# A change to a kernel

A Trainium2 kernel in raw Bass. Each change is traced through the code before it is run; then its result is given, and at the end why.

## The inputs

The reference program's inputs, by name, type and shape:

~~~text
x: float32 [16, 128, 1024]
ctx_4096: float32 [16, 128, 1024]
L0_xattn_Wq: float32 [512, 128]
L0_xattn_Wk: float32 [512, 128]
L0_xattn_Wv: float32 [512, 128]
L0_xattn_Wo: float32 [128, 512]
L0_xattn_bo: float32 [128]
L0_xattn_g: float32 [1, 128, 1]
L0_ffn_qweight: int32 [512, 1024]
L0_ffn_scales: float32 [1024, 1]
L0_ffn_zeros: float32 [1024, 1]
L0_ffn_bias: float32 [1024]
~~~

## The kernel

This version passes the check below. Parts that the changes do not touch are left out, as marked.

~~~python
from contextlib import ExitStack
import numpy as np
import concourse.bass as bass
from concourse import mybir
F32 = mybir.dt.float32
F32R = mybir.dt.float32r
F16 = mybir.dt.float16
BF16 = mybir.dt.bfloat16
I32 = mybir.dt.int32
ALU = mybir.AluOpType
ACT = mybir.ActivationFunctionType
AX_X = mybir.AxisListType.X
P = 128
# ... lines 14 to 26 left out
def build(nc, x, ctx_in, wq, wk, wv, wo, bo, g, qweight, scales, zeros, bias, out):
    NB, DIM, N = x.shape
# ... lines 29 to 32 left out
    TC = N // P
# ... lines 34 to 39 left out
    with ExitStack() as ctx:
        def sb(name, shape, dt=F32):
            return ctx.enter_context(nc.sbuf_tensor(name, shape, dt))
        def psum(name, shape):
            return ctx.enter_context(nc.psum_tensor(name, shape, F32))
        def sem(name):
            return ctx.enter_context(nc.semaphore(name))
# ... lines 47 to 50 left out
        neg_half = sb("neg_half", [P, TC])
        eps_col = sb("eps_col", [P, 1])
        minus_col = sb("minus_col", [P, 1])
# ... lines 54 to 67 left out
        x_in = [sb(f"x_in{s}", [P, N]) for s in range(2)]
        c_in = [sb(f"c_in{s}", [P, N]) for s in range(2)]
        x_res = sb("x_res", [P, N])
        xn = sb("xn", [P, N])
        xn_hi = [sb(f"xn_hi{s}", [P, N], F16) for s in range(2)]
# ... lines 73 to 86 left out
        g_undo = sb("g_undo", [P, 1])
        gs_undo = sb("gs_undo", [P, 1])
        stats1 = sb("stats1", [P, 2, 6])
# ... lines 90 to 95 stand in the diff
        q_sum = sb("q_sum", [P, QR, HEADS])
        q_rec = sb("q_rec", [P, QR, HEADS])
        q_range = sb("q_range", [P, 2 * HEADS])
# ... lines 99 to 116 left out
        og = sb("og", [P, N])
# ... lines 118 to 120 left out
        x2 = sb("x2", [P, N])
# ... lines 122 to 124 left out
        rstd2 = sb("rstd2", [P, 1])
        nm2 = sb("nm2", [P, 1])
        nmr2 = sb("nmr2", [P, 1])
        rs2 = sb("rs2", [P, 1])
        x2n = og[:].rearrange("p (t r) -> p t r", t=2)
# ... lines 130 to 135 left out
        x2n_hi, x2n_lo = (spare[:].bitcast(F16)[:, h * N:(h + 1) * N] for h in range(2))
# ... lines 137 to 140 left out
        q_packed = [t[:].bitcast(I32) for t in (og, sq, spare, x2)]
# ... lines 142 to 181 left out
        x_loaded = [sem(f"x_loaded{s}") for s in range(2)]
        c_loaded = [sem(f"c_loaded{s}") for s in range(2)]
        xres_loaded = sem("xres_loaded")
# ... lines 185 to 192 stand in the diff
        chi_done = sem("chi_done")
        clo_done = sem("clo_done")
# ... lines 195 to 246 left out
        x2n_done = sem("x2n_done")
        rows_split = sem("rows_split")
        ident16_done = sem("ident16_done")
        rs_steps = sem("rs_steps")
# ... lines 251 to 259 left out
        x2hi_done = sem("x2hi_done")
# ... lines 261 to 264 left out
        def begun(value):
            return value > 0
        def loads(b, s):
            return 8 * (b - s) + 16
# ... lines 269 to 279 left out
        x2_next, x2_last, y_last = x_in[(NB - 2) % 2], xn, spare
# ... lines 281 to 283 left out
        def _(sp):
# ... lines 285 to 299 left out
            for k, src in enumerate((scales.rearrange("(t p) a -> t (p a)", p=P),
                                     zeros.rearrange("(t p) a -> t (p a)", p=P),
                                     bias.rearrange("(t p) -> t p", p=P))):
# ... lines 303 to 315 left out
            def turn_q(b, p, name):
                tok, turned, done, turned_sem = ((q_tok_hi, q_hi, qhi_done, qhi_turned) if name == "hi" else
# ... lines 318 to 321 left out
                elif name == "lo":
# ... lines 323 to 325 left out
            def turn_k(b, j, name):
                tok, turned, done, turned_sem = ((k_hi, k_t_hi, khi_done, khi_turned) if name == "hi" else
                                                 (k_lo, k_t_lo, klo_done, klo_turned))
                sp.wait_ge(done, TURNED * b + j + 1)
                if b > 0:
                    sp.wait_ge(m_ready, b)
                sp.dma_start_transpose(turned[:, :, j * P:(j + 1) * P], tok[j][:]).then_inc(turned_sem, 16)
            def iteration(i, s, do_a, do_c, do_f):
                a, c, f = i, i - 1, i - 2
                if i == NB:
                    turn_q(END, 3, "hi")
                    turn_q(END, 3, "lo")
                    for turned, tok, done, turned_sem in ((x2_hi, x2n_hi, x2hi_done, x2hi_turned),
# ... lines 339 to 347 left out
                if i == NB + 1:
                    for h in range(2):
                        sp.wait_ge(y_done, 2 * END + h + 1)
                        sp.dma_start(halves(out[END])[h], halves(y_last)[h]).then_inc(y_stored, 16)
# ... lines 352 to 359 stand in the diff
                        sp.wait_ge(w_converted, 2 * RC)
# ... lines 361 to 368 stand in the diff
                    turn_k(a, 1, "lo")
                if do_c:
                    turn_q(c, 3, "hi")
                    turn_q(c, 2, "lo")
                    turn_q(c, 3, "lo")
                if do_a:
# ... lines 375 to 378 left out
                    for p in range(2):
                        turn_q(a, p, "hi")
                        turn_q(a, p, "lo")
                if do_f and i != END:
                    sp.wait_ge(y_done, 2 * (f + 1))
                    sp.dma_start(out[f], y[:]).then_inc(y_stored, 16)
                if i == END:
                    turn_q(a, 2, "hi")
                    turn_q(a, 2, "lo")
            for i in range(FIRST, LAST):
                iteration(i, i % 2, 0 <= i < NB, 0 <= i - 1 < NB, 0 <= i - 2 < NB)
            sp.wait_ge(y_stored, 16 * (NB + 1))
        @block.gpsimd
        def _(pool):
            nc.gpsimd.memset(ident[:], 0.0).then_inc(consts_made, 1)
            nc.gpsimd.memset(ones[:], 1.0).then_inc(consts_made, 1)
            nc.gpsimd.memset(neg_half[:], -0.5).then_inc(consts_made, 1)
            nc.gpsimd.memset(eps_col[:], LN_EPS).then_inc(consts_made, 1)
            nc.gpsimd.memset(minus_col[:], -1.0).then_inc(consts_made, 1)
# ... lines 398 to 405 left out
            def iteration(i, s, do_n, do_a, do_c, do_f):
                n, a, c, f = i + 1, i, i - 1, i - 2
                def scale_q(b, p):
# ... lines 409 to 411 left out
                    nc.gpsimd.tensor_tensor(rec, rec, q_range[:], ALU.mult).then_inc(qfit_done, 1)
                    pool.wait_ge(qfit_done, 4 * b + p + 1)
                    nc.gpsimd.tensor_tensor(pair, pair, rec.unsqueeze(2).to_broadcast([P, 2 * HEADS, DH]),
                                            ALU.mult).then_inc(qs_done, 1)
                def low_c():
                    pool.wait_ge(chi_done, n + 1)
                    nc.gpsimd.tensor_tensor(c_lo[:], c_in[1 - s][:], c_hi[:].bitcast(F32),
# ... lines 419 to 427 stand in the diff
                        pool.wait_ge(qlo_turned[p - 2], 16 * (b + 1))
                    elif begun(16 * b):
                        pool.wait_ge(qlo_turned[p + 2], 16 * b)
                    nc.gpsimd.tensor_tensor(q_tok_lo[p % 2][:], q_exp[:, 2 * p:2 * p + 2, :].rearrange("p t d -> p (t d)"),
                                            q_tok_hi[p % 2][:], ALU.subtract).then_inc(qlo_done, 1)
                def low_k(b, j):
                    pool.wait_ge(khi_done, TURNED * b + j + 1)
                    if begun(b):
                        pool.wait_ge(klo_turned, 16 * TURNED * b)
# ... lines 437 to 442 stand in the diff
                def add_x2(h):
                    pool.wait_ge(att_done, 2 * c + h + 1)
                    if h == 0:
# ... lines 446 to 448 left out
                        else:
                            pool.wait_ge(x2n_done, c)
                    nc.gpsimd.tensor_tensor(halves(x2)[h], halves(og)[h], halves(x_res)[h], ALU.add).then_inc(x2_done, 1)
                def fit_norm():
                    pool.wait_ge(n2_moved, c + 1)
                    nc.gpsimd.tensor_tensor(rn[:], n2[:], neg_half[:], ALU.pow).then_inc(rn_done, 1)
                def split_rows():
                    both = rows_in[:, 1:3, :]
                    pool.wait_ge(rows_split, 1)
                    nc.gpsimd.tensor_tensor(both, both, row_parts[:, :, 0, :], ALU.subtract).then_inc(rows_split, 1)
                    pool.wait_ge(rows_split, 3)
                    nc.gpsimd.tensor_tensor(row_parts[:, :, 2, :], both, row_parts[:, :, 1, :],
                                            ALU.subtract).then_inc(rows_split, 1)
                def add_y(h):
                    pool.wait_ge(ymul_done, 2 * f + h + 1)
                    nc.gpsimd.tensor_tensor(halves(y)[h], halves(y)[h], halves(x2)[h], ALU.add).then_inc(y_done, 1)
                def fit_x2(b):
                    pool.wait_ge(stats2_done, b + 1)
                    if begun(b):
                        pool.wait_ge(x2n_done, b)
                    nc.gpsimd.tensor_tensor(ve2[:], mv2[:, 1:2], eps_col[:], ALU.add).then_inc(rstd2_steps, 1)
                    nc.gpsimd.tensor_tensor(nm2[:], mv2[:, 0:1], minus_col[:], ALU.mult).then_inc(rstd2_steps, 1)
                    pool.wait_ge(rstd2_steps, 4 * b + 1)
                    nc.gpsimd.tensor_tensor(rstd2[:], ve2[:], neg_half[:, 0:1], ALU.pow).then_inc(rstd2_steps, 1)
                    pool.wait_ge(rstd2_steps, 4 * b + 3)
                    nc.gpsimd.tensor_tensor(nmr2[:], nm2[:], rstd2[:], ALU.mult).then_inc(rstd2_steps, 1)
                if i == NB:
# ... lines 476 to 478 left out
                    nc.gpsimd.tensor_tensor(halves(y)[1], halves(y)[1], halves(x2)[1], ALU.add).then_inc(y_done, 1)
                    for h in range(HALVES):
                        part = slice(4 * h, 4 * h + 4)
                        pool.wait_ge(n2_moved, NB + h)
                        nc.gpsimd.tensor_tensor(rn[:, part], n2[:, part], neg_half[:, part], ALU.pow).then_inc(rn_done, 1)
                    fit_x2(END)
                    return
                if i == NB + 1:
                    return
                if i == FIRST:
                    fit_x()
                    low_c()
# ... lines 491 to 500 stand in the diff
                low_k(a, 1)
                if do_c:
# ... lines 503 to 510 left out
                if do_f:
# ... lines 512 to 514 left out
                if do_f and i != END:
# ... lines 516 to 518 left out
                if do_c and i != END:
                    fit_norm()
                low_q(a, 1)
                if i == END:
                    fit_norm()
                    scale_q(a, 2)
# ... lines 525 to 535 stand in the diff
            def set_up():
                act.wait_ge(wt_ready, 1)
                nc.scalar.activation(wk_hi[:], ps_ta[:], ACT.Copy).then_inc(whi_done, 1)
            def move_vo():
                act.wait_ge(vo_ready, 1)
                for q in range(2):
                    nc.scalar.activation(vo[:].rearrange("p (k q o) -> p q k o", q=2, o=P)[:, q],
                                         ps_o[q][:].rearrange("p (k o) -> p k o", k=HC), ACT.Copy).then_inc(vo_moved, 1)
            def convert_nibble(m, high):
                act.wait_ge(nibble_done, 2 * m + high + 1)
                nc.scalar.activation(w_int[:, high, m], nibble_of(m, high), ACT.Copy).then_inc(w_converted, 1)
            def iteration(i, s, do_n, do_a, do_c, do_f):
                n, a, c, f = i + 1, i, i - 1, i - 2
                def exp_k(b, sums, j):
                    act.wait_ge(kmax_done, 4 * b + j + 1)
                    bias = k_nmax[:, j:j + 1]
                    if j < TURNED:
                        if begun(b):
                            act.wait_ge(kexp_done, 4 * (b - 1) + j + 1)
                        nc.scalar.activation(k_bias[:, j:j + 1], bias, ACT.Identity,
                                             bias=k_lift[:]).then_inc(kbias_done, 1)
                        act.wait_ge(kbias_done, TURNED * b + j + 1)
                        bias = k_bias[:, j:j + 1]
# ... lines 559 to 564 left out
                    nc.scalar.activation(k_exp[:, j % 2, :], ps_k[:], ACT.Exp, bias=bias,
                                         accum_out=k_sum[:, sums, j:j + 1]).then_inc(kexp_done, 1)
                def high_k(b, j):
                    act.wait_ge(kexp_done, 4 * b + j + 1)
                    if begun(b):
                        act.wait_ge(khi_turned, 16 * TURNED * b)
                        act.wait_ge(klo_done, TURNED * (b - 1) + j + 1)
                    nc.scalar.activation(k_hi[j][:], k_exp[:, j, :], ACT.Copy).then_inc(khi_done, 1)
                def high_c():
                    act.wait_ge(c_loaded[1 - s], loads(n, 1 - s))
                    if begun(8 * n):
                        act.wait_ge(k_ready, 8 * n)
                    nc.scalar.activation(c_hi[:], c_in[1 - s][:], ACT.Copy).then_inc(chi_done, 1)
                def move_rs():
                    act.wait_ge(rs_ready, f + 1)
                    if begun(2 * f):
                        act.wait_ge(y_ready, 2 * f)
                    nc.scalar.activation(rs_t[:], ps_o[1][:, 0:P], ACT.Copy).then_inc(rs_moved, 1)
                def part_rows(part):
# ... lines 584 to 586 left out
                    nc.scalar.activation(row_parts[:, :, part, :], rows_in[:, 1:3, :], ACT.Copy).then_inc(rows_split, 1)
                def load_ahead():
                    if i == 1:
                        act.wait_ge(rows_placed, 16 * 12)
                    if do_c:
                        if begun(c):
                            act.wait_ge(x2_done, 2 * c)
# ... lines 594 to 609 stand in the diff
                def high_q(b, p):
                    act.wait_ge(qs_done, 4 * b + p + 1)
                    if p >= 2:
                        act.wait_ge(qhi_turned[p - 2], 16 * (b + 1))
                        act.wait_ge(qlo_done, 4 * b + p - 1)
                    elif begun(16 * b):
                        act.wait_ge(qhi_turned[p + 2], 16 * b)
                        act.wait_ge(qlo_done, 4 * b + p - 1)
                    nc.scalar.activation(q_tok_hi[p % 2][:], q_exp[:, 2 * p:2 * p + 2, :].rearrange("p t d -> p (t d)"),
                                         ACT.Copy).then_inc(qhi_done, 1)
                def move_tk(k):
                    t0, fc = 4 * (k % 2), k // 2
                    act.wait_ge(tk_ready, TK * a + k + 1)
                    if k == 0 and begun(a):
                        act.wait_ge(m_ready, a)
                    nc.scalar.activation(k_t[:, t0:t0 + 4, fc * P:(fc + 1) * P],
                                         (ps_ta, ps_tb)[k % 2][:].rearrange("p (t c) -> p t c", t=4),
                                         ACT.Copy).then_inc(tk_moved, 1)
                def move_tc(h):
# ... lines 629 to 631 left out
                    if h == 0 and begun(n - 1):
                        act.wait_ge(m_ready, n - 1)
                    nc.scalar.activation(c_t_hi[1 - s][:, 4 * h:4 * h + 4, :], turned, ACT.Identity,
                                         scale=c_fit[:]).then_inc(cthi_done, 1)
                    nc.scalar.activation(c_t[1 - s][:, 4 * h:4 * h + 4, :], turned, ACT.Identity,
                                         scale=c_fit[:]).then_inc(tc_moved, 1)
                def move_m(b):
                    act.wait_ge(m_ready, b + 1)
                    if begun(b):
# ... lines 641 to 644 left out
                    nc.scalar.activation(m_t[:], ps_m[:], ACT.Identity, scale=g_fit[:]).then_inc(m_moved, 1)
                def square(h):
# ... lines 647 to 650 left out
                    if h == 0 and begun(c):
# ... lines 652 to 654 left out
                    nc.scalar.activation(halves(sq)[h], ps_o[h][:], ACT.Square, bias=bo_col[:],
                                         scale=g_undo[:]).then_inc(sq_done, 1)
                def weigh(h):
                    if do_f and h == 0:
                        act.wait_ge(x2lo_done, f + 1)
                    nc.scalar.activation(halves(og)[h], ps_o[h][:], ACT.Identity, bias=bogs_col[:],
                                         scale=gs_undo[:]).then_inc(og_done, 1)
                def squares(h):
# ... lines 663 to 668 stand in the diff
                    act.wait_ge(rs_steps, 4 * b + 1)
                    nc.scalar.activation(rs_rest[:], rs_parts[:, 0, 0:1], ACT.Identity, bias=total[:],
                                         scale=-1.0).then_inc(rs_steps, 1)
                    act.wait_ge(rs_steps, 4 * b + 2)
                    nc.scalar.activation(rs_parts[:, 0:3, 1], rs_rest[:].to_broadcast([P, 3]),
                                         ACT.Copy).then_inc(rs_steps, 1)
# ... lines 675 to 698 stand in the diff
                                         ACT.Copy).then_inc(wot_moved, 1)
                    act.wait_ge(wfit_steps, 3)
                    nc.scalar.activation(wq_hi[:], ps_q[:], ACT.Identity, scale=w_fit[:]).then_inc(whi_done, 1)
# ... lines 702 to 706 left out
                    high_k(n, 0)
                    return
                if i == NB:
                    move_m(c)
# ... lines 711 to 718 stand in the diff
                    weigh(1)
                    split_rs(f, rs2)
                    act.wait_ge(rs_ready, f + 1)
                    act.wait_ge(y_ready, 2 * f)
                    nc.scalar.activation(rs_t[:], ps_ta[:, 0:P], ACT.Copy).then_inc(rs_moved, 1)
                    return
                if i == NB + 1:
                    act.wait_ge(rstd2_steps, 4 * NB)
                    for h in range(HALVES):
                        nc.scalar.activation(x2n[:, h, :], x2_last[:].rearrange("p (r t) -> p t r", t=2)[:, h, :],
                                             ACT.Identity, bias=nmr2[:], scale=rstd2[:],
                                             accum_out=rs2_part[:, h:h + 1]).then_inc(x2n_done, 1)
                    act.wait_ge(y_ready, 2 * f)
                    for h in range(HALVES):
                        act.wait_ge(tx_ready, h + 1)
                        nc.scalar.activation(x2_hi[:, 4 * h:4 * h + 4, :],
                                             ps_o[h][:].rearrange("p (t c) -> p t c", t=4),
                                             ACT.Copy).then_inc(txhi_done, 1)
                    act.wait_ge(x2n_done, NB + 1)
                    nc.scalar.activation(rs2[:], rs2_part[:, 0:1], ACT.Identity,
                                         bias=rs2_part[:, 1:2]).then_inc(rs2_added, 1)
                    act.wait_ge(rs2_added, 1)
                    split_rs(f, rs2)
                    act.wait_ge(rs_ready, f + 1)
                    nc.scalar.activation(rs_t[:], ps_ta[:, 0:P], ACT.Copy).then_inc(rs_moved, 1)
                    return
                if i == 0:
# ... lines 746 to 748 left out
                    high_k(a, 1)
# ... lines 750 to 772 left out
                    exp_q(6)
                    high_q(a, 1)
# ... lines 775 to 780 stand in the diff
                    move_tc(0)
                    exp_k(n, 1 - s, 1)
                    move_tc(1)
# ... lines 784 to 795 stand in the diff
                    split_rs(f, rs2)
                exp_q(1)
# ... lines 798 to 801 left out
                if do_f:
# ... lines 803 to 813 left out
                if do_c:
                    squares(1)
                load_ahead()
# ... lines 817 to 824 stand in the diff
                if do_n:
                    move_tc(1)
# ... lines 827 to 832 left out
        def _(dve):
            def low_wk():
                dve.wait_ge(whi_done, 1)
                nc.vector.tensor_tensor(wk_lo[:], ps_ta[:], wk_hi[:].bitcast(F32), ALU.subtract).then_inc(wlo_done, 1)
            def low_wq():
                dve.wait_ge(whi_done, 2)
                nc.vector.scalar_tensor_tensor(out=wq_lo[:], in0=ps_q[:], scalar=w_fit[:], in1=wq_hi[:], op0=ALU.mult,
                                               op1=ALU.subtract).then_inc(wlo_done, 1)
            def set_up_rows():
                dve.wait_ge(rows_loaded, 48)
                scale, zero = rows_in[:, 0, :], rows_in[:, 1, :]
                nc.vector.reciprocal(inv_scale, scale).then_inc(zero_steps, 1)
                dve.wait_ge(zero_steps, 1)
                nc.vector.tensor_tensor(zero, zero, inv_scale, ALU.mult).then_inc(zero_steps, 1)
                dve.wait_ge(zero_steps, 2)
                nc.vector.tensor_scalar(zero, zero, ROUND, None, ALU.add).then_inc(zero_steps, 1)
                dve.wait_ge(zero_steps, 3)
                nc.vector.tensor_scalar(zero, zero, ROUND, -1.0, ALU.subtract, ALU.mult).then_inc(zero_steps, 1)
                row_bias = rows_in[:, 2, :]
                nc.vector.tensor_tensor(row_bias, row_bias, inv_scale, ALU.mult).then_inc(zero_steps, 1)
# ... lines 853 to 857 left out
            def set_up_top():
# ... lines 859 to 861 left out
                nc.vector.tensor_scalar(g_unit[:], v_top[:], UNIT_FLOOR, C_RANGE * P / G_RANGE, ALU.max,
                                        ALU.mult).then_inc(gfit_steps, 1)
                dve.wait_ge(gfit_steps, 1)
                nc.vector.reciprocal(g_fit[:], g_unit[:]).then_inc(gfit_steps, 1)
                nc.vector.tensor_scalar(g_back[:], g_unit[:], q_scale / Q_RANGE, None, ALU.mult).then_inc(gfit_steps, 1)
                dve.wait_ge(gfit_steps, 3)
                dve.wait_ge(gs_done, 1)
                nc.vector.tensor_scalar(gs_back[:], g_back[:], gs_col[:], None, ALU.mult).then_inc(gfit_steps, 1)
# ... lines 870 to 877 left out
            def iteration(i, s, do_n, do_a, do_c, do_f):
# ... lines 879 to 887 left out
                def shift_q(j):
                    heads = ps_q[:].rearrange("p (h d) -> p h d", h=HEADS)
                    dve.wait_ge(q_ready, 8 * a + j + 1)
                    if i == 0 and j == 2:
                        dve.wait_ge(vo_ready, 1)
                    nc.vector.tensor_reduce(q_nmax[:, j, :], heads, op=ALU.max, axis=AX_X,
                                            negate=True).then_inc(qmax_done, 1)
                    dve.wait_ge(qmax_done, 8 * a + j + 1)
                    if begun(4 * (a - 1) + j // 2 + 1):
                        dve.wait_ge(qlo_done, 4 * (a - 1) + j // 2 + 1)
                    nc.vector.tensor_tensor(q_exp[:, j, :].rearrange("p (h d) -> p h d", h=HEADS), heads,
                                            q_nmax[:, j, :].unsqueeze(2).to_broadcast([P, HEADS, DH]),
                                            ALU.add).then_inc(qsub_done, 1)
                def sum_q(b, p):
                    two = slice(2 * p, 2 * p + 2)
                    dve.wait_ge(qexp_done, 8 * b + 2 * p + 2)
                    nc.vector.tensor_reduce(q_sum[:, two, :], q_exp[:, two, :].rearrange("p t (h d) -> p t h d", h=HEADS),
                                            op=ALU.add, axis=AX_X).then_inc(qsum_done, 1)
                    dve.wait_ge(qsum_done, 4 * b + p + 1)
                    nc.vector.reciprocal(q_rec[:, two, :], q_sum[:, two, :]).then_inc(qrec_done, 1)
# ... lines 908 to 928 left out
                def stats_x2(source):
                    if begun(4 * c):
                        dve.wait_ge(rstd2_steps, 4 * c)
                    for h in range(HALVES):
                        dve.wait_ge(x2_done, 2 * c + h + 1)
                        nc.vector.bn_stats(stats2[:, h, :], halves(source)[h]).then_inc(stats2_part, 1)
                    dve.wait_ge(stats2_part, 2 * (c + 1))
                    nc.vector.bn_aggr(mv2[:], stats2[:].rearrange("p a b -> p (a b)")).then_inc(stats2_done, 1)
# ... lines 937 to 939 left out
                def undo_g():
# ... lines 941 to 943 left out
                    if do_c:
                        dve.wait_ge(og_done, 2 * (c + 1))
                    nc.vector.tensor_scalar(g_undo[:], c_unit[:], g_back[:], None, ALU.mult).then_inc(fit_steps, 1)
                    nc.vector.tensor_scalar(gs_undo[:], c_unit[:], gs_back[:], None, ALU.mult).then_inc(fit_steps, 1)
                def split_g(b):
                    dve.wait_ge(krec_done, b + 1)
                    dve.wait_ge(g_ready, b + 1)
                    if begun(2 * b):
                        dve.wait_ge(out_ready, 2 * b)
                    nc.vector.tensor_tensor(g_hi, ps_o[0][:].rearrange("p (c o) -> p c o", c=HC),
                                            k_rec[:].unsqueeze(2).to_broadcast([P, HC, P]),
                                            ALU.mult).then_inc(ghi_done, 1)
                    dve.wait_ge(ghi_done, b + 1)
                    for fc in range(HC):
                        nc.vector.scalar_tensor_tensor(out=g_lo[:, fc, :], in0=ps_o[0][:, fc * P:(fc + 1) * P],
                                                       scalar=k_rec[:, fc:fc + 1], in1=g_hi[:, fc, :],
                                                       op0=ALU.mult, op1=ALU.subtract).then_inc(glo_done, 1)
                def scale_y(h):
                    dve.wait_ge(y_ready, 2 * f + h + 1)
                    if h == 0 and begun(16 * f):
                        dve.wait_ge(y_stored, 16 * f)
                    nc.vector.tensor_tensor(halves(y)[h], ps_m[:], halves(scale_bc)[h],
                                            ALU.mult).then_inc(ymul_done, 1)
                def attend(b, h):
                    dve.wait_ge(rb_ready, 2 * b + h + 1)
                    dve.wait_ge(og_done, 2 * b + h + 1)
                    nc.vector.tensor_tensor(halves(og)[h], halves(og)[h], ps_o[h][:], ALU.mult).then_inc(att_done, 1)
                def add_x(b, h, x2_of):
                    if h == 0:
                        dve.wait_ge(xres_loaded, 16 * (b + 1))
                        dve.wait_ge(xnlo_done, NB)
                    dve.wait_ge(att_done, 2 * b + h + 1)
                    nc.vector.tensor_tensor(halves(x2_of)[h], halves(og)[h], halves(x_res)[h], ALU.add).then_inc(x2_done, 1)
                def write_y(b, h, y_of, x2_of):
# ... lines 978 to 980 left out
                    nc.vector.tensor_tensor(halves(y_of)[h], (ps_m, ps_q)[h][:], halves(scale_bc)[h],
                                            ALU.mult).then_inc(ymul_done, 1)
                    dve.wait_ge(ymul_done, 2 * b + h + 1)
# ... lines 984 to 989 stand in the diff
                def abs_c():
                    dve.wait_ge(c_loaded[1 - s], loads(n, 1 - s))
                    if begun(n):
                        dve.wait_ge(cabs_ready, n)
                    nc.vector.tensor_reduce(c_abs[:], c_in[1 - s][:], op=ALU.max, axis=AX_X,
                                            apply_absolute_value=True).then_inc(cabs_done, 1)
# ... lines 996 to 1002 stand in the diff
                    dve.wait_ge(stats1_part, 2 * (n + 1))
                def mean_x():
                    nc.vector.bn_aggr(mv1[:], stats1[:].rearrange("p a b -> p (a b)")).then_inc(stats1_done, 1)
# ... lines 1006 to 1022 stand in the diff
                                            apply_absolute_value=True).then_inc(wabs_done, 1)
                    low_wk()
                    dve.wait_ge(wabs_ready, 1)
                    nc.vector.tensor_reduce(w_top[:], ps_m[:, 0:P], op=ALU.max, axis=AX_X).then_inc(wfit_steps, 1)
                    dve.wait_ge(wfit_steps, 1)
                    nc.vector.tensor_scalar(w_unit[:], w_top[:], UNIT_FLOOR, 1.0 / W_RANGE, ALU.max,
                                            ALU.mult).then_inc(wfit_steps, 1)
# ... lines 1030 to 1037 left out
                if i == NB:
                    dve.wait_ge(y_ready, 2 * f)
                    nc.vector.tensor_tensor(halves(y)[1], ps_q[:], halves(scale_bc)[1], ALU.mult).then_inc(ymul_done, 1)
                    low_x2(f)
                    for h in range(HALVES):
                        dve.wait_ge(n2_ready, NB + h)
# ... lines 1044 to 1051 left out
                    dve.wait_ge(stats2_part, 2 * NB)
                    nc.vector.bn_aggr(mv2[:], stats2[:].rearrange("p a b -> p (a b)")).then_inc(stats2_done, 1)
                    write_y(f, 0, y, x2_next)
                    return
                if i == NB + 1:
                    for h in range(HALVES):
                        dve.wait_ge(txhi_done, h + 1)
                        nc.vector.tensor_tensor(x2_lo[:, 4 * h:4 * h + 4, :],
                                                ps_o[h][:].rearrange("p (t c) -> p t c", t=4),
                                                x2_hi[:, 4 * h:4 * h + 4, :], ALU.subtract).then_inc(txlo_done, 1)
                    write_y(f - 1, 1, y, x2_next)
# ... lines 1063 to 1065 left out
                if i == 0:
                    shift_q(0)
# ... lines 1068 to 1070 left out
                    shift_q(1)
                    pick_nibbles(0)
                    max_k(a, 2)
                    shift_q(2)
# ... lines 1075 to 1078 left out
                    shift_q(3)
                    set_up_gains()
                    shift_q(4)
                    set_up_top()
                    sum_q(a, 0)
                    invert_k()
                    shift_q(5)
                    abs_c()
                    sum_q(a, 1)
                    shift_q(6)
# ... lines 1089 to 1095 stand in the diff
                    max_k(n, 0)
                    split_g(a)
                    sum_q(a, 2)
                    max_k(n, 1)
                    low_tc(n, 1 - s, 0)
                    sum_q(a, 3)
                    return
                shift_q(0)
# ... lines 1104 to 1107 left out
                if do_f:
                    low_x2(f)
                shift_q(1)
                max_k(a, 3)
                shift_q(2)
                sum_q(a, 0)
                shift_q(3)
                if do_f:
# ... lines 1116 to 1120 left out
                shift_q(4)
                invert_k()
                sum_q(a, 1)
                if do_f and i != END:
                    scale_y(1)
                shift_q(5)
# ... lines 1127 to 1129 left out
                shift_q(6)
                undo_g()
                if do_c:
                    floor_n2()
                if i == END:
                    shift_q(7)
                    sum_q(a, 2)
                    sum_q(a, 3)
                    for h in range(HALVES):
                        attend(c, h)
                        add_x(c, h, x2_next)
                    split_g(a)
                    stats_x2(x2_next)
# ... lines 1143 to 1160 stand in the diff
            pe.wait_ge(consts_made, 11)
            pe.wait_ge(wqk_loaded, 32)
# ... lines 1163 to 1182 left out
            def iteration(i, s, do_n, do_a, do_c, do_f):
# ... lines 1184 to 1188 left out
                def project_k(b, j, parts=(0, 1)):
# ... lines 1190 to 1195 left out
                    if begun(4 * b + j):
# ... lines 1197 to 1200 left out
                def project_q(j):
                    tc = slice(j * P, (j + 1) * P)
                    if j == 0:
                        pe.wait_ge(xnhi_done, a + 1)
                        pe.wait_ge(xnlo_done, a + 1)
                        if a == 0:
                            pe.wait_ge(wlo_done, 2)
                    if begun(8 * a + j):
                        pe.wait_ge(qsub_done, 8 * a + j)
                    three(ps_q[:], xn_hi[s][:, tc], xn_lo[s][:, tc], wq_hi[:], wq_lo[:]).then_inc(q_ready, 1)
# ... lines 1211 to 1242 left out
                def mix_m(t0, t1):
                    if t0 == 0:
                        pe.wait_ge(khi_turned, 16 * TURNED * (a + 1))
                        pe.wait_ge(klo_turned, 16 * TURNED * (a + 1))
                        pe.wait_ge(tk_moved, TK * (a + 1))
                        pe.wait_ge(tc_moved, 2 * (a + 1))
                        pe.wait_ge(ctlo_done, 2 * (a + 1))
                        if i == 0:
                            pe.wait_ge(vtop_done, 1)
                        if do_c:
                            pe.wait_ge(m_moved, c + 1)
                        if do_f:
                            pe.wait_ge(ymul_done, 2 * (f + 1) - (i == END))
                    for t in range(t0, t1):
                        three(ps_m[:, 0:TURNED * P], c_t_hi[s][:, t, :], c_t_lo[s][:, t, :], k_t_hi[:, t, :],
                              k_t_lo[:, t, :], start=(t == 0), stop=False)
                        last = nc.tensor.matmul(ps_m[:, TURNED * P:], c_t[s][:, t, :], k_t[:, t, :], start=False,
                                                stop=(t == TC - 1))
                    if t1 == TC:
                        last.then_inc(m_ready, 1)
# ... lines 1263 to 1269 left out
                def spread_rn():
                    pe.wait_ge(rn_done, c + 1)
                    pe.wait_ge(og_done, 2 * (c + 1))
                    if do_n:
                        pe.wait_ge(ctop_done, n + 1)
                    for t in range(TC):
                        last = nc.tensor.transpose(ps_o[t // 4][:, (t % 4) * P:(t % 4 + 1) * P],
                                                   rn[:, t:t + 1].to_broadcast([P, P]), ident[:])
                        if t % 4 == 3:
                            last.then_inc(rb_ready, 1)
# ... lines 1280 to 1425 left out
                if i == 0:
# ... lines 1427 to 1440 left out
                    mix_m(0, 4)
# ... lines 1442 to 1444 left out
                    mix_m(4, 6)
                    project_q(7)
                    mix_m(6, TC)
# ... lines 1448 to 1461 left out
                if do_f:
# ... lines 1463 to 1465 left out
                if do_f:
# ... lines 1467 to 1470 left out
                if do_f and i != END:
                    feed_forward(1, (0, 1))
                project_q(5)
                if do_c:
# ... lines 1475 to 1478 left out
                if do_c:
                    norm_rows()
                if do_n:
                    spread_c()
# ... lines 1483 to 1493 stand in the diff
                mix_m(4, TC)
            pipeline(iteration)
# ... lines 1496 to 1510 left out
~~~

## The check

Each version is built for the chip and then run in the instruction-level simulator with its race detector on. The run must end, and the outputs must be finite and agree with the reference within bounds. A version can fail by a data race, a semaphore race, a deadlock, NaN or inf, wrong values, a read of memory that it has not written, or a refusal by the build. The simulator fills memory that was never written with NaN and refuses most reads of bytes that still belong to an earlier tile.

## Change 1, to the kernel above

~~~diff
--- before.py
+++ after.py
@@ -90,6 +90,8 @@
         mv1 = sb("mv1", [P, 2])
         ve1 = sb("ve1", [P, 1])
         rstd1 = sb("rstd1", [P, 1])
+        nm1 = sb("nm1", [P, 1])
+        nmr1 = sb("nmr1", [P, 1])
         QR = 8
         q_exp = sb("q_exp", [P, QR, HID])
         q_nmax = sb("q_nmax", [P, QR, HEADS])
@@ -185,8 +187,7 @@
         y_stored = sem("y_stored")
         stats1_part = sem("stats1_part")
         stats1_done = sem("stats1_done")
-        ve1_done = sem("ve1_done")
-        rstd1_done = sem("rstd1_done")
+        rstd1_steps = sem("rstd1_steps")
         xn_done = sem("xn_done")
         xnhi_done = sem("xnhi_done")
         xnlo_done = sem("xnlo_done")
@@ -352,8 +353,6 @@
                     return
                 if do_a:
                     turn_k(a, 0, "hi")
-                    turn_k(a, 0, "lo")
-                    turn_k(a, 1, "hi")
                 if do_f:
                     sp.wait_ge(x2hi_done, f + 1)
                     if f == 0:
@@ -361,8 +360,13 @@
                     else:
                         sp.wait_ge(y_ready, 2 * f)
                     sp.dma_start_transpose(x2_hi, x2n_hi).then_inc(x2hi_turned, 16)
+                if do_a:
+                    turn_k(a, 0, "lo")
+                if do_f:
                     sp.wait_ge(x2lo_done, f + 1)
                     sp.dma_start_transpose(x2_lo, x2n_lo).then_inc(x2lo_turned, 16)
+                if do_a:
+                    turn_k(a, 1, "hi")
                 if do_c:
                     turn_q(c, 2, "hi")
                 if do_a:
@@ -419,9 +423,14 @@
                                             ALU.subtract).then_inc(clo_done, 1)
                 def fit_x():
                     pool.wait_ge(stats1_done, n + 1)
-                    nc.gpsimd.tensor_tensor(ve1[:], mv1[:, 1:2], eps_col[:], ALU.add).then_inc(ve1_done, 1)
-                    pool.wait_ge(ve1_done, n + 1)
-                    nc.gpsimd.tensor_tensor(rstd1[:], ve1[:], neg_half[:, 0:1], ALU.pow).then_inc(rstd1_done, 1)
+                    if begun(n):
+                        pool.wait_ge(xn_done, n)
+                    nc.gpsimd.tensor_tensor(ve1[:], mv1[:, 1:2], eps_col[:], ALU.add).then_inc(rstd1_steps, 1)
+                    nc.gpsimd.tensor_tensor(nm1[:], mv1[:, 0:1], minus_col[:], ALU.mult).then_inc(rstd1_steps, 1)
+                    pool.wait_ge(rstd1_steps, 4 * n + 1)
+                    nc.gpsimd.tensor_tensor(rstd1[:], ve1[:], neg_half[:, 0:1], ALU.pow).then_inc(rstd1_steps, 1)
+                    pool.wait_ge(rstd1_steps, 4 * n + 3)
+                    nc.gpsimd.tensor_tensor(nmr1[:], nm1[:], rstd1[:], ALU.mult).then_inc(rstd1_steps, 1)
                 def low_q(b, p):
                     pool.wait_ge(qhi_done, 4 * b + p + 1)
                     if p >= 2:
@@ -437,6 +446,7 @@
                     nc.gpsimd.tensor_tensor(k_lo[j][:], k_exp[:, j, :], k_hi[j][:], ALU.subtract).then_inc(klo_done, 1)
                 def low_x():
                     pool.wait_ge(xnhi_done, n + 1)
+                    pool.wait_ge(xn_done, n + 1)
                     if begun(8 * a):
                         pool.wait_ge(q_ready, 8 * a)
                     nc.gpsimd.tensor_tensor(xn_lo[1 - s][:], xn[:], xn_hi[1 - s][:], ALU.subtract).then_inc(xnlo_done, 1)
@@ -491,10 +501,10 @@
                     low_x()
                     pool.wait_ge(gs_done, 1)
                     nc.gpsimd.tensor_tensor(bogs_col[:], bo_col[:], gs_col[:], ALU.mult).then_inc(bogs_done, 1)
-                    low_k(n, 0)
                     return
                 if do_f:
                     fit_x2(f)
+                low_k(a, 0)
                 if do_c:
                     scale_q(c, 2)
                     scale_q(c, 3)
@@ -525,11 +535,10 @@
                     scale_q(a, 3)
                     low_q(a, 2)
                     return
-                low_x()
-                low_k(n, 0)
                 if do_c:
                     add_x2(0)
                     add_x2(1)
+                low_x()
             pipeline(iteration)
         @block.scalar
         def _(act):
@@ -594,16 +603,25 @@
                         nc.scalar.dma_start(x_res[:], x[c]).then_inc(xres_loaded, 16)
                     if i < NB - 2:
                         act.wait_ge(xn_done, i + 1)
+                        act.wait_ge(xnhi_done, i + 1)
                         nc.scalar.dma_start(x_in[s][:], x[i + 2]).then_inc(x_loaded[s], 16)
                         act.wait_ge(clo_done, i + 1)
                         act.wait_ge(cabs_done, i + 1)
                         act.wait_ge(tc_ready, 2 * (i + 1))
                         nc.scalar.dma_start(c_in[s][:], ctx_in[i + 2]).then_inc(c_loaded[s], 16)
                 def high_x():
-                    act.wait_ge(xn_done, n + 1)
+                    act.wait_ge(rstd1_steps, 4 * (n + 1))
+                    act.wait_ge(x_loaded[1 - s], loads(n, 1 - s))
                     if begun(8 * a):
                         act.wait_ge(q_ready, 8 * a)
-                    nc.scalar.activation(xn_hi[1 - s][:], xn[:], ACT.Copy).then_inc(xnhi_done, 1)
+                        act.wait_ge(xnlo_done, n - 1)
+                    nc.scalar.activation(xn_hi[1 - s][:], x_in[1 - s][:], ACT.Identity, bias=nmr1[:],
+                                         scale=rstd1[:]).then_inc(xnhi_done, 1)
+                def norm_x():
+                    if begun(n):
+                        act.wait_ge(xnlo_done, n)
+                    nc.scalar.activation(xn[:], x_in[1 - s][:], ACT.Identity, bias=nmr1[:],
+                                         scale=rstd1[:]).then_inc(xn_done, 1)
                 def exp_q(j):
                     act.wait_ge(qsub_done, 8 * a + j + 1)
                     nc.scalar.activation(q_exp[:, j, :], q_exp[:, j, :], ACT.Exp, scale=w_unit[:]).then_inc(qexp_done, 1)
@@ -663,6 +681,7 @@
                     square(h)
                     weigh(h)
                 def split_rs(b, total):
+                    act.wait_ge(x2n_done, b + 1)
                     if begun(b):
                         act.wait_ge(rs_ready, b)
                     nc.scalar.activation(rs_parts[:, 0:3, 0], total[:].to_broadcast([P, 3]), ACT.Copy).then_inc(rs_steps, 1)
@@ -675,24 +694,26 @@
                     act.wait_ge(rs_steps, 4 * b + 3)
                     nc.scalar.activation(rs_parts[:, 0:3, 2], rs_parts[:, 0:3, 1], ACT.Identity, bias=rs_rest[:],
                                          scale=-1.0).then_inc(rs_steps, 1)
-                def normalise_x2():
+                def turned_x2():
+                    return (x2_next if f == NB - 2 else x2)[:].rearrange("p (r t) -> p t r", t=2)
+                def high_x2():
                     act.wait_ge(rstd2_steps, 4 * (f + 1))
-                    if begun(f):
-                        act.wait_ge(rs_steps, 4 * f)
-                    source = x2_next if f == NB - 2 else x2
-                    nc.scalar.activation(x2n, source[:].rearrange("p (r t) -> p t r", t=2), ACT.Identity,
-                                         bias=nmr2[:], scale=rstd2[:], accum_out=rs2[:]).then_inc(x2n_done, 1)
-                def high_x2():
-                    act.wait_ge(x2n_done, f + 1)
                     if f == 0:
                         act.wait_ge(w_converted, 2 * RC)
                     if begun(f):
                         act.wait_ge(x2hi_turned, 16 * f)
                         act.wait_ge(x2lo_done, f)
-                    nc.scalar.activation(x2n_hi, og[:], ACT.Copy).then_inc(x2hi_done, 1)
+                    nc.scalar.activation(x2n_hi.rearrange("p (t r) -> p t r", t=2), turned_x2(), ACT.Identity,
+                                         bias=nmr2[:], scale=rstd2[:]).then_inc(x2hi_done, 1)
+                def normalise_x2():
+                    if begun(f):
+                        act.wait_ge(rs_steps, 4 * f)
+                    nc.scalar.activation(x2n, turned_x2(), ACT.Identity, bias=nmr2[:], scale=rstd2[:],
+                                         accum_out=rs2[:]).then_inc(x2n_done, 1)
                 if i == FIRST:
                     high_x()
                     high_c()
+                    norm_x()
                     set_up()
                     act.wait_ge(wt_ready, 3)
                     nc.scalar.activation(wo_t, ps_tb[:].rearrange("p (k o) -> p k o", k=HC),
@@ -711,8 +732,8 @@
                     high_q(END, 3)
                     act.wait_ge(x2_done, 2 * c)
                     nc.scalar.dma_start(x_res[:], x[c]).then_inc(xres_loaded, 16)
+                    high_x2()
                     normalise_x2()
-                    high_x2()
                     square(0)
                     square(1)
                     weigh(0)
@@ -775,6 +796,7 @@
                     exp_q(7)
                     high_x()
                     move_m(a)
+                    norm_x()
                     load_ahead()
                     exp_k(n, 1 - s, 0)
                     high_k(n, 0)
@@ -784,12 +806,11 @@
                     return
                 if i > 1:
                     move_m(c)
-                high_k(a, 1)
                 if do_f:
+                    high_x2()
                     normalise_x2()
                 exp_q(0)
-                if do_f:
-                    high_x2()
+                high_k(a, 1)
                 exp_k(a, s, 2)
                 high_q(c, 2)
                 if do_f:
@@ -817,8 +838,9 @@
                 high_q(a, 1)
                 exp_q(6)
                 if do_n:
+                    high_x()
                     move_tc(0)
-                    high_x()
+                    norm_x()
                     exp_k(n, 1 - s, 0)
                     high_k(n, 0)
                 exp_q(7)
@@ -984,6 +1006,7 @@
                     nc.vector.tensor_tensor(halves(y_of)[h], halves(y_of)[h], halves(x2_of)[h], ALU.add).then_inc(y_done, 1)
                 def low_x2(b):
                     dve.wait_ge(x2hi_done, b + 1)
+                    dve.wait_ge(x2n_done, b + 1)
                     if begun(b):
                         dve.wait_ge(x2lo_turned, 16 * b)
                     nc.vector.tensor_tensor(x2n_lo, og[:], x2n_hi, ALU.subtract).then_inc(x2lo_done, 1)
@@ -996,7 +1019,7 @@
                 def stats_x():
                     dve.wait_ge(x_loaded[1 - s], loads(n, 1 - s))
                     if begun(n):
-                        dve.wait_ge(ve1_done, n)
+                        dve.wait_ge(rstd1_steps, 4 * n)
                         dve.wait_ge(xn_done, n)
                     for h in range(HALVES):
                         nc.vector.bn_stats(stats1[:, h, :], halves(x_in[1 - s])[h]).then_inc(stats1_part, 1)
@@ -1006,17 +1029,9 @@
                 def top_c():
                     dve.wait_ge(cabs_ready, n + 1)
                     nc.vector.tensor_reduce(c_top[:], ps_o[1][:, 0:P], op=ALU.max, axis=AX_X).then_inc(ctop_done, 1)
-                def norm_x():
-                    dve.wait_ge(rstd1_done, n + 1)
-                    if begun(n):
-                        dve.wait_ge(xnhi_done, n)
-                        dve.wait_ge(xnlo_done, n)
-                    nc.vector.tensor_scalar(xn[:], x_in[1 - s][:], mv1[:, 0:1], rstd1[:], ALU.subtract,
-                                            ALU.mult).then_inc(xn_done, 1)
                 if i == FIRST:
                     stats_x()
                     mean_x()
-                    norm_x()
                     abs_c()
                     dve.wait_ge(wt_ready, 2)
                     nc.vector.tensor_reduce(w_abs[:], ps_q[:], op=ALU.max, axis=AX_X,
@@ -1089,7 +1104,6 @@
                     stats_x()
                     mean_x()
                     shift_q(7)
-                    norm_x()
                     undo_g()
                     top_c()
                     fit_c()
@@ -1143,18 +1157,17 @@
                     return
                 top_c()
                 fit_c()
-                norm_x()
+                sum_q(a, 2)
                 max_k(n, 0)
-                sum_q(a, 2)
                 low_tc(n, 1 - s, 0)
-                shift_q(7)
                 if do_c:
                     for h in range(HALVES):
                         attend(c, h)
+                shift_q(7)
+                if do_c:
+                    stats_x2(x2)
                 max_k(n, 1)
                 sum_q(a, 3)
-                if do_c:
-                    stats_x2(x2)
             pipeline(iteration)
         @block.tensor
         def _(pe):
@@ -1483,11 +1496,12 @@
                     project_k(n, 0)
                 if i == END:
                     project_q(7)
-                mix_m(0, 4)
+                mix_m(0, 2)
+                if do_c:
+                    spread_rn()
                 if do_n:
                     project_q(7)
-                if do_c:
-                    spread_rn()
+                mix_m(2, 4)
                 if do_n:
                     transpose_c(1)
                     project_k(n, 1)
~~~

### Trace

1. Hunks in order.
 - Allocation: `nm1`, `nmr1`, each [P,1] fp32. Semaphores `ve1_done` and `rstd1_done` become `rstd1_steps`.
 - SP queue: order of `turn_k(a,0,"lo")` and `turn_k(a,1,"hi")` against the x2 transposes.
 - Pool: `fit_x` has four steps; `low_x` waits also on `xn_done`; `low_k(n,0)` becomes `low_k(a,0)` one iteration later; `low_x` goes last.
 - Scalar: `high_x` reads `x_in` directly; new `norm_x`; `split_rs` waits on `x2n_done`; `high_x2` goes before `normalise_x2` and reads x2; `high_k(a,1)` follows `exp_q(0)`.
 - Vector: `low_x2` waits on `x2n_done`; `norm_x` removed; `attend` and `stats_x2` moved.
 - PE: `mix_m` split 0-2, `spread_rn`, 2-4.

2. `rstd1_steps` counts. Four increments per trip. At n=0: ve1 and nm1 bring it to 2, rstd1 to 3, nmr1 to 4. The wait `4 * n + 1` before rstd1 needs ve1. Could nm1 alone meet it? Pool instructions follow program order per core, and the instruction completes when all cores do; nm1 completing before ve1 would need every core to finish nm1, hence ve1. The printed `fit_x2` uses the identical form, `4 * b + 1` then `4 * b + 3`, so the pattern is accepted in the passing kernel. At `4n+3`, ve1, nm1 and rstd1 are all needed. Closed.

3. Does the next `fit_x` overwrite rstd1/nmr1 before readers finish? Readers outside `fit_x` itself are `high_x` and `norm_x`, both on Scalar. `pool.wait_ge(xn_done, n)` covers `norm_x` of n-1. `high_x` of n-1 was issued before `norm_x` on the same strict FIFO queue, so its completion precedes. Whether the detector accepts this depends on same-engine completion order; ScalarE is strict FIFO by the Trainium skill's TensorE page. `stats1_done` also feeds: `stats_x` waits `xn_done, n`. Nothing weaker remains.

4. `mv1` readers: formerly `norm_x` on Vector and ve1; now ve1 and nm1 on Pool. `mean_x` writes mv1 after `stats_x` has waited `rstd1_steps, 4 * n`, which includes nm1. Closed.

5. `x_in` reuse. `load_ahead` at i waits `xn_done, i + 1` and `xnhi_done, i + 1` before loading x[i+2] into `x_in[s]`. x[i] was normalised at iteration i-1 as n=i, so counts i+1 are right. At i=0: `norm_x` for n=1 precedes `load_ahead`, but the waits need only 1 from FIRST. `stats_x` completed before, via rstd1_steps. Closed. The last use, `x2_next = x_in[(NB-2)%2]`, is written at END by `add_x` on Vector. That buffer held x[NB-2], whose `high_x`/`norm_x` happened in iteration NB-3. `add_x` waits `xnlo_done, NB`, which requires `low_x` for n=NB-1, which waits `xn_done, NB` and `xnhi_done, NB`. Closed.

6. `x2_last = xn`: last reader of xn is `low_x`, with `xnlo_done, NB`. Writer `norm_x` is before it. Closed by `dve.wait_ge(xnlo_done, NB)`.

7. `xn_hi[1-s]` rewritten by `high_x` at n. Readers of n-2: PE `project_q` of a=n-2, covered by `q_ready, 8*a` with a=n-1 (8 per trip, so n-1 trips, that is batches 0..n-2). `low_x` of n-2: `xnlo_done, n - 1`. At n=1, a=0: the guard `begun(0)` is false, and the buffer is fresh. Right. Was the `norm_x` wait removed with Vector necessary? New `norm_x` waits `xnlo_done, n` (low_x of n-1 read xn). xn's other reader was `high_x`, gone. Closed.

8. Scalar order and deadlock over x: iteration i≥1: `high_x` waits `rstd1_steps, 4(n+1)`. Pool `fit_x` and its place lie in left-out lines; `stats_x` in the steady Vector branch is left out also (1127-1129 or thereabouts). Needed: Pool reaches `fit_x` before depending on Scalar past `high_x`. Pool after it prints `low_q(a,1)`, `add_x2`, `low_x`. `fit_x` in old code served Vector's `norm_x` ahead of `high_x`; the same relation holds.

9. `fit_x` new wait `xn_done, n`: produced in iteration i-1 on Scalar. At i=0, n=1: `xn_done, 1` comes from FIRST. No cycle.

10. FIRST on Scalar: `high_x` waits rstd1_steps 4: Vector `stats_x`, `mean_x`, Pool `fit_x`. Then `high_c` waits on c_loaded, and Pool `low_c` follows `fit_x`. `norm_x` then has no waits. Vector's `abs_c` no longer follows norm_x. Then Pool `low_x`. Fine.

11. Pool `low_k(n,0)` at FIRST removed; `low_k(a,0)` runs at i≥1 for a=i. For i=0, lines 491-510 are partly omitted. The visible context is: after the FIRST return, `if do_f: fit_x2(f)`, `low_k(a, 0)`, `if do_c: scale_q...`, then `low_k(a, 1)` after. This branch is not i==0 only; Pool has no printed i==0 return, so i=0 runs `low_k(0,0)` too. Count per batch: j=0 and j=1, `klo_done` increments 2 per trip, order preserved. Good.

12. Who waits on klo_done? `high_k(b,j)` waits `klo_done, TURNED*(b-1)+j+1`. At iteration i, `high_k(n,0)` waits `klo_done, 2(n-1)+1` = 2i+1: needs `low_k(i,0)`, at the start of Pool iteration i. Fine. `exp_k(n, j)` writes `k_exp[:, j%2]`: `exp_k(n,·,0)` overwrites k_exp[0]. But also `exp_k(a, s, 2)` in iteration a writes `k_exp[:, 0]` and must wait for `low_k(a,0)`; lines 559-564 are left out and hold such waits presumably. Previously `low_k(n,0)` also ran on Pool concurrently, so the wait was needed before; at j=2, klo_done of `TURNED*b+1` is available after `low_k(a,0)`.

13. Pool blocking before `low_k(a,0)`: `fit_x2(f)` waits `stats2_done, f+1`, from Vector `stats_x2(x2)` in iteration i-1, and `x2n_done, f`, from iteration i-1. Vector's i-1 tail: `max_k(n,1)`, `sum_q` after. Then `low_k(a,0)` waits `khi_done, 2a+1` from Scalar i-1, and `klo_turned, 16*2*a`, meaning all batch a-1 turns on SP. Batch a-1's second "lo" turn on SP sits at SP iteration i-1, needing `low_k(a-1,1)` at Pool i-1. Fine.

14. SP order at i: `turn_k(a,0,hi)`; x2hi, waiting `x2hi_done, f+1` from Scalar `high_x2` at start of i, needing `rstd2_steps` from Pool's `fit_x2`; then `turn_k(a,0,lo)`, needing `low_k(a,0)`; then x2lo, needing Vector `low_x2(f)`, after `x2n_done`; then `turn_k(a,1,hi)`, needing `high_k(a,1)`. Scalar i: `move_m(c)`, `high_x2`, `normalise_x2`, `exp_q(0)`, `high_k(a,1)`. `exp_q(0)` needs `shift_q(0)` on Vector, needing `project_q(0)`. `high_k(a,1)` waits `khi_turned, 16*2*a`: batch a-1. No cycle seen. Vector `low_x2` comes after `shift_q(0)`, as before.

15. `high_x2` writes `x2n_hi`, half of `spare`. The x2n_hi region as `(p (t r))` with t=2 matches x2n's view of og `(t r)`, source `(r t)` → `p t r`. Bias and scale agree, so hi = fp16 of the same value. Legal: three-dim views, pointer scalars. Does it wait for x2 to be complete? `rstd2_steps` implies stats2 done, which waited `x2_done` for both halves of x2. Does `normalise_x2` writing og depend on anything lost? og readers: `add_x2` (x2_done, implied), `low_x2(f-1)` reading og before. `weigh` waits x2lo_done first. For og overwritten by `normalise_x2` at f, previous contents were weighed and attended, consumed by `add_x2`, complete. Its `rstd2_steps` wait now sits in `high_x2`, immediately before on the same queue: engine waits in order. Closed.

16. x2 overwritten by `add_x2` on Pool: the printed wait is `pool.wait_ge(x2n_done, c)`, f of i is c-1: x2n_done for batch c-1. `normalise_x2` is now the last reader on Scalar after `high_x2`. `add_y(h)` on Pool also reads x2 and comes earlier on that queue; Pool's own waits in between (in `fit_x`) likely cover it. Closed. rstd2/nmr2 rewritten in `fit_x2(b)` after `x2n_done, b`. Closed likewise.

17. Old `high_x2` waited `x2n_done`; `split_rs` now waits `x2n_done, b+1` for rs2, since that was inherited. Also at NB+1: x2n_done there increments twice; `x2n_done, NB+1` is waited already and f=NB-1, so `b+1=NB` is weaker. Final f: first half raises count to NB, second to NB+1. A wait of NB on own-engine semaphore after NB+1: harmless. At NB: f=NB-2, `x2n_done, NB-1`. Fine.

18. `rs_steps, 4 * f` in `normalise_x2` protects rs2. Unchanged.

19. At i=NB, `high_x2` precedes `normalise_x2` with `rstd2_steps, 4(NB-1)`, f=NB-2, source `x2_next`. rstd2 there comes from Pool END or NB lines; same wait as earlier. SP's NB path waits on omitted lines for x2. `low_x2(f)` on Vector at NB waits x2n. Fine. `w_converted` wait at f==0 is before the spare write: spare serves as q_packed; og too is q_packed, and `normalise_x2` previously ran without it, now after it. Stronger. But x2 is also.

20. Vector tail: old `norm_x`; `max_k(n,0)`; `sum_q`; `low_tc`; `shift_q(7)`; `attend`. New: `sum_q(a,2)`, `max_k(n,0)`, `low_tc(n,..,0)`, `attend`, `shift_q(7)`, `stats_x2`, `max_k(n,1)`, `sum_q(a,3)`. PE tail: `transpose_c(0)` presumably, `project_k(n,0)`, `mix_m(0,2)`, `spread_rn`, `project_q(7)`, `mix_m(2,4)`, `transpose_c(1)`, `project_k(n,1)`. `attend` needs `rb_ready` from `spread_rn`, now before `project_q(7)`: consistent. `spread_rn` waits rn_done (Pool fit_norm), og_done, and `ctop_done, n+1` (Vector `top_c`, first). Fine. `project_q(7)` waits `qsub_done, 8a+7`: shift_q(6), before. Good.

21. `stats_x2(x2)` on Vector waits `x2_done, 2c+2` from Pool `add_x2`, which now precedes `low_x`. In old Pool order `low_x` came first. Before `add_x2`, Pool ran `low_q(a,1)`, needing Scalar `high_q(a,1)`; that needs `scale_q`, `sum_q(a,1)`, earlier. `add_x2` needs att_done and x_res loaded. x_res load is in Scalar `load_ahead`, before. Then `max_k(n,1)` after stats_x2 waits on `project_k(n,1)`, needing exp_k/max_k(n,0) reading ps_k: Scalar `exp_k(n,0)` waits kmax (Vector before). Scalar: `exp_q(6)`, `high_x`, `move_tc(0)`, `norm_x`, `exp_k(n,0)`, `high_k(n,0)`, `exp_q(7)`. `norm_x` waits `xnlo_done, n`: low_x of n-1=a, at the end of Pool iteration i-1. Available. `high_x` waits `q_ready, 8*a` : previous batch. Fine. `low_tc(n,0)` needs move_tc(0), which needs transpose_c, whose place precedes; `high_x` now sits before `move_tc(0)`, needing only Pool `fit_x`. If Pool's `fit_x` stands in 503-518, before `low_q(a,1)`, no dependence on `move_tc`. Closed so far as printed.

22. `mix_m(0,2)` then `spread_rn`: `mix_m` accumulates in ps_m; `spread_rn` writes ps_o. Other writers of ps_m between? `project_q(7)` writes ps_q. At i=0 the split stays as printed. At END: `project_q(7)`, `mix_m(0,2)`, `spread_rn`, `mix_m(2,4)`; do_n false. `three(... stop=False)` unaffected. `mix_m(0,·)` waits `khi_turned` and `klo_turned` for a: SP turn_k(a,1,lo), needing `low_k(a,1)`. SP blocks x2lo before it: available. m_moved c+1: Scalar early. Pool `low_k(a,1)` follows; fine. At END `attend` on Vector precedes `split_g`; unchanged.

23. At i=0 Vector, `norm_x` removed; `stats_x` waits `rstd1_steps, 4`, `xn_done, 1`. Fine. Scalar i=0: `high_x` (n=1), `move_m(0)`, `norm_x` waiting `xnlo_done, 1` from FIRST. `load_ahead` at i=0 follows.

24. Weighing: every removed wait has a counterpart, except `norm_x`'s `xnhi_done, n`, whose reader of xn is gone. Riskiest new access is `high_x2`'s direct write and x2 read, closed by `rstd2_steps, 4 * (f + 1)` and `x2hi_turned`/`x2lo_done`. Residual doubt: left-out places of `fit_x` and `exp_k`'s waits. Forecast: it passes.

Verdict before the run: it passes the check (chance of passing: 77 in 100).

### Result

The version passed the check.

## Why change 1 passed

A near version failed with a data race:

~~~text
RaceCondition: Single-core race (core 0)
READ(rs2) without proper synchronization with prior op WRITE(rs2) which is Activation instruction #101, but this READ is only synchronized with Activation instructions through #99.
Prior Instruction I-2096 : ACT Activation out=[dt.float32@og_set:[[1024, 128], [1, 1024]], dt.float32@rs2_set:[[1, 128], [1, 1]]] in=[dt.float32@x2_set:[[1024, 128], [1, 2], [2, 512]], dt.float32@nmr2_set:[[1, 128], [1, 1]], dt.float32@rstd2_set:[[1, 128], [1, 1]], 0] func=ActivationFunctionType.Identity  update:S[x2n_done]++1
[cut]
~~~

From that version to this one:

~~~diff
--- before.py
+++ after.py
@@ -682,4 +682,5 @@
                     weigh(h)
                 def split_rs(b, total):
+                    act.wait_ge(x2n_done, b + 1)
                     if begun(b):
                         act.wait_ge(rs_ready, b)
~~~

The weakest place is `rs2`. `normalise_x2` fills it through `accum_out=rs2[:]`, and `split_rs(f, rs2)` later reads it on the same Scalar queue.

Before the change, `high_x2` ran after `normalise_x2` and opened with `act.wait_ge(x2n_done, f + 1)`. That wait also covered every later Scalar read of `rs2`. The change runs `high_x2` first, straight from x2, so it drops that wait. `low_x2` gains one, but on Vector; in the steady iteration Scalar meets it only after `split_rs`, for instance through `act.wait_ge(x2lo_done, f + 1)` in `weigh`.

The line that keeps it right is `act.wait_ge(x2n_done, b + 1)` at the head of `split_rs`. With b = f it needs the increment of that batch's `normalise_x2`.

The near version lacks only this line. Its message names the writer: an Activation with outputs `og_set` and `rs2_set`, source `x2_set`, `update:S[x2n_done]++1`, counted #101. The read is synchronized only through #99. The reader is cut; likely it is the first activation of `split_rs`, reading `total[:].to_broadcast([P, 3])`.

The deciding rule comes from the message: program order on ScalarE does not order a read after a write. The Trainium skill's VectorE page reports a ScalarE accumulator output read stale by the next instruction. Here other activations stand between, so harm on a chip is not run.

The trace in hindsight. The forecast was right. Step 17 decided it: it ties the wait that left `high_x2` to the new `x2n_done, b+1` in `split_rs`, and its counts for NB and NB+1 hold. Step 24 names the `high_x2` write as riskiest; the near run shows the `rs2` read was the fragile one. Step 8 (place of `fit_x`), step 12 (waits in `exp_k`) and step 21 (place of `fit_x` again) rested on left-out lines. The pass settles in the simulator that those orders raise no race or deadlock. The value 2 for `TURNED` in steps 11 to 14 was also taken without its definition.

To carry over. When a reordering removes a wait from one helper, list every later read on that engine which the wait also covered, accumulator outputs included, and check that each still comes after a wait that covers it or an explicit drain, since for such reads queue order alone does not satisfy the race detector.
